# A change to a kernel

A Trainium2 kernel in raw Bass. Each change is traced through the code before it is run; then its result is given, and at the end why.

## The inputs

The reference program's inputs, by name, type and shape:

~~~text
x: float32 [2048, 128]
adj: int32 [2048, 2048]
L0_gnn_W: float32 [128, 128]
L0_gnn_b_W: float32 [128]
L0_gnn_a_vec: float32 [256]
L0_gnn_b_a: float32 [1]
L0_ffn_Wr: float32 [128, 64]
L0_ffn_br: float32 [64]
L0_ffn_W1: float32 [64, 128, 256]
L0_ffn_b1: float32 [64, 256]
L0_ffn_W2: float32 [64, 256, 128]
L0_ffn_b2: float32 [64, 128]
~~~

## The kernel

This version passes the check below. Parts that the changes do not touch are left out, as marked.

~~~python
from contextlib import ExitStack
import concourse.bass as bass
from concourse import mybir
def build(nc, x, adj, weights, biases, w1, b1, w2, b2, out):
    F32, BF16, I32, U32 = mybir.dt.float32, mybir.dt.bfloat16, mybir.dt.int32, mybir.dt.uint32
    ALU, ACT = mybir.AluOpType, mybir.ActivationFunctionType
    AX = mybir.AxisListType
    P = 128
    N, D = x.shape
    T = N // P
    E = b2.shape[0]
    HID = w2.shape[2] * P
    HB = HID // P
    TOPK = 2
    GRP = 4
    START = [0, 4, 8, 10, 12, 14, 15, T]
    NG = len(START) - 1
    SIZE = [START[q + 1] - START[q] for q in range(NG)]
    SLOT = [0, GRP, 0, 2, GRP, GRP + 2, GRP + 3]
    COUNTED = 2
    LAST = [START[q + 1] - 1 for q in range(NG)]
    PLACED = [(0, 0, 9), (0, 1, 10), (0, 2, 11), (0, 3, 11), (1, 4, 13), (1, 5, 13), (1, 6, 13), (1, 7, 15), (2, 8, 15), (2, 9, 15)]
    EARLY = 3
    NORMED = [(5 + 2 * i, 2 * i) for i in range(5)]
    LNS = [(t, t + 2) for t in range(0, T - 2, 2)] + [(T - 2, T - 1), (T - 1, T)]
    CB = 4
    ROW = D + 2
    ID_COL, GATE_COL = D, D + 1
    NB = TOPK * N // P + 1
    NG2 = (NB + 1) // 2
    STRIDE = N + 2
    DUMP = TOPK * N
    PAIRS = NB + E - 1
    UH, UY, UG = 4, 2, 8
    UW, RING, LATE = 4, 48, 4
    PACK = 4
    WORDS = -(-PAIRS // PACK)
    TAB = PACK * WORDS
    assert TOPK * E == P and TAB <= P and NB <= 64 and E <= 64
    EPS = 1e-5
    SLOPE = 0.2
    PENALTY = 2.0 ** 53
    HIGHEST = 3.0e38
    MAGIC = 1.5 * 2.0 ** 23
    ROUND = (P - 1) / (2.0 * P)
    AHEAD = 3
    ctx = ExitStack()
    with ctx:
        def sb(name, shape, dt=F32):
            return ctx.enter_context(nc.sbuf_tensor(name, shape, dt))
        def sem(name):
            return ctx.enter_context(nc.semaphore(name))
        table = nc.dram_tensor("table", (E * STRIDE + TOPK * P, ROW), I32, kind="Internal").ap()
        result = nc.dram_tensor("result", (DUMP + E + TOPK * P, D), F32, kind="Internal").ap()
        HEAD = 8
        arena = sb("arena", [P, HEAD * HID + 12 * N + 2 * T])
        def carver(at):
            def carve(width, *dims):
                view = arena[:, at[0]:at[0] + width]
                at[0] += width
                return view
            return carve
# ... lines 63 to 95 left out
        rows_in = sb("rows_in", [P, NG2, 2, ROW])
        rows_out = rows_in[:, 0:T, :, :]
        x2T = sb("x2T", [P, GRP * P])
        a2rep, bwrep, a2w = (x2T[:, k * P:(k + 1) * P] for k in range(3))
        ident = sb("ident", [P, P])
        before = sb("before", [P, P], BF16)
# ... lines 102 to 107 left out
        before_f, upto_f, upto_h = (sb(f"{k}_f", [E + 1, E]) for k in ("before", "upto", "upto_half"))
# ... lines 109 to 116 left out
        padrow = sb("padrow", [P, 1 + TOPK, ROW])
        first_row = sb("first_row", [E, 1])
        pad_at = sb("pad_at", [E, 1], I32)
        sidx = sb("sidx", [P, 1])
        halves = sb("halves", [E, 1])
        turn_e = sb("turn_e", [E, 1])
        edge = sb("edge", [E + 1, 1])
        mark = sb("mark", [E, 3])
        frac = sb("frac", [E, 1])
        num = sb("num", [E, 3])
        r_lo, r_hi, r_blk = (sb(f"r_{k}", [E + 1, TAB]) for k in ("lo", "hi", "blk"))
        r_slot, r_hot = (sb(f"r_{k}", [E, TAB]) for k in ("slot", "hot"))
        b1_s = sb("b1_s", [E, HID])
        pidx_i = sb("pidx_i", [P, 1], I32)
        pidx = sb("pidx", [P, 1])
        ids = sb("ids", [P, T, TOPK], I32)
        expo = sb("expo", [P, T])
        wts = sb("wts", [P, 2 * D + E + 4])
        w_s, wt_s, wr_s = wts[:, 0:D], wts[:, D:2 * D + 1], wts[:, 2 * D + 1:2 * D + 1 + E]
        a_s, bw_c = wts[:, 2 * D + 1 + E:2 * D + 3 + E], wts[:, 2 * D + 3 + E:2 * D + 4 + E]
        a_sum = sb("a_sum", [P, 1])
        bss = sb("bss", [P, D + 1 + E])
        hbias, br_s = bss[:, 0:D + 1], bss[:, D + 1:D + 1 + E]
        b2_s = sb("b2_s", [TOPK * E, D])
        st = sb("st", [P, T, 6])
        mv = sb("mv", [P, T, 2])
        ve = sb("ve", [P, T])
        rstd = sb("rstd", [P, T])
        ve2, rstd2 = ve, rstd
        total = sb("total", [P, T])
        spread = sb("spread", [P, T])
        off = sb("off", [P, D])
        tneg = sb("tneg", [P, T])
        r8 = sb("r8", [P, T])
        c_lo = sb("c_lo", [P, T])
        rinv = sb("rinv", [P, T])
        top8 = sb("top8", [P, GRP, 8])
        idx8 = sb("idx8", [P, GRP, 8], U32)
        idxf = sb("idxf", [P, T, TOPK])
        hot = sb("hot", [P, TOPK, 2 * GRP, E])
        both = sb("both", [P, 2 * GRP, E], BF16)
        cnt = sb("cnt", [P, COUNTED + 1, E], BF16)
        cnt_t = sb("cnt_t", [P, 2, E], BF16)
        rk = sb("rk", [P, TOPK, GRP, E])
        rank = sb("rank", [P, TOPK, GRP])
        pos = sb("pos", [P, T, TOPK], I32)
        gd = sb("gd", [P, T])
        ge = sb("ge", [P, T])
        gs = sb("gs", [P, T])
        gate = sb("gate", [P, TOPK, T])
        nm2 = sb("nm2", [P, T])
        bank = [ctx.enter_context(nc.psum_tensor(f"bank{i}", [P, 512], F32)) for i in range(8)]
        OB, M0, M1 = bank[4:6], bank[6], bank[7]
        LB, RB = [M0] * (NG - 2) + [bank[0], bank[1]], [M1] * (NG - 1) + [bank[2]]
        ends, coded, sides, b1_at = bank[0][0:E, 0:3], bank[4][0:1, 0:2 * WORDS], bank[5], bank[3][:, 0:HB * TAB]
        d_x = [sem(f"d_x{i}") for i in range(4)]
        d_wts = sem("d_wts")
        d_bss = sem("d_bss")
        d_bias = sem("d_bias")
        s_nm = sem("s_nm")
        s_xT3 = sem("s_xT3")
        d_w1 = sem("d_w1")
        d_w2 = sem("d_w2")
        d_late1 = [sem(f"d_late1_{i}") for i in range((E - RING) // LATE)]
        d_late2 = [sem(f"d_late2_{i}") for i in range((E - RING) // LATE)]
        d_adj = [sem(f"d_adj{i}") for i in range(4)]
        d_put = sem("d_put")
        d_tail = sem("d_tail")
        s_set = sem("s_set")
        s_rows = sem("s_rows")
        s_pad = sem("s_pad")
        s_half = sem("s_half")
        s_ids = sem("s_ids")
        s_const = sem("s_const")
        s_pool = sem("s_pool")
        s_prep = sem("s_prep")
        s_stat = sem("s_stat")
        s_rstd = sem("s_rstd")
        s_norm = sem("s_norm")
        s_norm3 = sem("s_norm3")
        s_lift = sem("s_lift")
        s_lifted = sem("s_lifted")
        s_xT = sem("s_xT")
        s_xTs = sem("s_xTs")
        s_wa = sem("s_wa")
        s_was = sem("s_was")
        s_tr = sem("s_tr")
        s_trs = sem("s_trs")
        s_h = sem("s_h")
        s_hs = sem("s_hs")
        s_pen = sem("s_pen")
        s_z = sem("s_z")
        s_s8 = sem("s_s8")
        s_rv = sem("s_rv")
        s_lo = sem("s_lo")
        s_low = sem("s_low")
        s_lk = sem("s_lk")
        s_pt = sem("s_pt")
        s_ea = sem("s_ea")
        s_o = sem("s_o")
        s_ri = sem("s_ri")
        s_x1 = sem("s_x1")
        s_spread = sem("s_spread")
        s_ve2 = sem("s_ve2")
        s_rstd2 = sem("s_rstd2")
        s_row = sem("s_row")
        s_x2t = sem("s_x2t")
        s_x2s = sem("s_x2s")
        s_lgp = sem("s_lgp")
        s_lg = sem("s_lg")
        s_dve = sem("s_dve")
        s_gd = sem("s_gd")
        s_ge = sem("s_ge")
        s_gate = sem("s_gate")
        s_both = sem("s_both")
        s_cnt = sem("s_cnt")
        s_rk = sem("s_rk")
        s_pos = sem("s_pos")
        s_comb = sem("s_comb")
        s_pl = sem("s_pl")
        s_ct = sem("s_ct")
        s_cts = sem("s_cts")
        s_b2 = sem("s_b2")
        s_base = sem("s_base")
        s_tp = sem("s_tp")
        s_tab = sem("s_tab")
        s_edge = sem("s_edge")
        s_num = sem("s_num")
        s_mark = sem("s_mark")
        s_frac = sem("s_frac")
        s_where = sem("s_where")
        s_step = sem("s_step")
        s_b1 = sem("s_b1")
        s_above = sem("s_above")
        s_gidx = sem("s_gidx")
        s_mask = sem("s_mask")
        s_zero = sem("s_zero")
        s_tri = sem("s_tri")
        e_g = [sem(f"e_g{i}") for i in range(UG)]
        e_w = sem("e_w")
        e_xt = sem("e_xt")
        e_xts = sem("e_xts")
        e_h = sem("e_h")
        e_ha = sem("e_ha")
        e_hb = sem("e_hb")
        e_y = sem("e_y")
        e_acc = sem("e_acc")
        e_gated = sem("e_gated")
        e_put = sem("e_put")
        e_last = sem("e_last")
        d_z = [sem(f"d_z{i}") for i in range(6)]
        s_f1 = sem("s_f1")
        s_f2 = sem("s_f2")
        d_out = sem("d_out")
        s_nm2 = sem("s_nm2")
        block = ctx.enter_context(nc.Block())
        def hp(p, b):
            return bank[2 * (p % 2) + b][:, 0:P]
        def yp(p):
            return bank[4 + p % UY][:, 0:D]
        def xp(b):
            return bank[6 + b % 2][:, 0:2 * P]
        def kept(q):
            return slice(SLOT[q], SLOT[q] + SIZE[q])
        def low(t):
            return low_r[:, t % 2, :]
        def load_words(engine, name, k, i0, i1):
            regs = [engine.alloc_register(f"{name}{i}") for i in range(i0, i1)]
            engine.load(regs, words[0:1, k, i0:i1])
            return [engine.snap(r, min_val=0, max_val=64 ** PACK - 1) for r in regs]
        def field(regs, p, most):
            return nc.s_assert_within(regs[p // PACK] // 64 ** (p % PACK) % 64, 0, most,
                                      skip_runtime_bounds_check_because="the table's numbers are in range by construction")
        def block_of(regs, p):
            return field(regs, p, NB - 1)
        def slot_of(regs, p):
            return field(regs, p, RING - 1)
        @block.sync
        def _(sp):
            xt = x.rearrange("(p t) d -> p t d", p=P)
            for c in range(4):
                sp.dma_start(xs[:, 4 * c:4 * c + 4, :], xt[:, 4 * c:4 * c + 4, :]).then_inc(d_x[c], 16)
            for k in range(TOPK):
                sp.dma_start(b2_s[k * E:(k + 1) * E, :], b2).then_inc(d_bias, 16)
            sp.dma_start(b1_s[:, :], b1).then_inc(d_bias, 16)
            for t in range(8, T):
                sp.wait_ge(s_lk, t - 3)
                e0, ne = (t - 8) * (RING // 8), RING // 8
                sp.dma_start(w2s[:, e0:e0 + ne, :, :], w2[:, e0:e0 + ne, :, :]).then_inc(d_w2, 16)
            for c in range(RING // HEAD):
                if c == 1:
                    sp.wait_ge(s_z, T)
                if c == RING // HEAD - 1:
                    sp.wait_ge(s_lk, T - 1)
                e0 = c * HEAD
                sp.dma_start(w1s[:, e0:e0 + HEAD, :], w1[:, e0:e0 + HEAD, :]).then_inc(d_w1, 16)
            for c in range((E - RING) // LATE):
                e0, u0 = RING + c * LATE, c * LATE
                done = NB + u0 + LATE - 1
                sp.wait_ge(e_w, done)
                sp.dma_start(w1s[:, u0:u0 + LATE, :], w1[:, e0:e0 + LATE, :]).then_inc(d_late1[c], 16)
                sp.wait_ge(e_y, done)
                sp.dma_start(w2s[:, u0:u0 + LATE, :, :], w2[:, e0:e0 + LATE, :, :]).then_inc(d_late2[c], 16)
            sp.wait_ge(e_put, 16 * NB)
            zt = result[0:DUMP, :].rearrange("(k p t) d -> p k t d", k=TOPK, p=P)
            for c in range(2):
                sp.dma_start(zl[:, 0, 8 * c:8 * c + 8, :], zt[:, 0, 8 * c:8 * c + 8, :]).then_inc(d_z[c], 16)
            for c in range(4):
                sp.dma_start(zl[:, 1, 4 * c:4 * c + 4, :], zt[:, 1, 4 * c:4 * c + 4, :]).then_inc(d_z[2 + c], 16)
            ot = out.rearrange("(p t) d -> p t d", p=P)
            for c in range(4):
                sp.wait_ge(s_f2, c + 1)
                sp.dma_start(ot[:, 4 * c:4 * c + 4, :], xs[:, 4 * c:4 * c + 4, :]).then_inc(d_out, 16)
            sp.wait_ge(d_out, 64)
        @block.gpsimd
        def _(pool):
            def link(ins, n=[0]):
                n[0] += 1
                ins.then_inc(s_pl, 1)
                pool.wait_ge(s_pl, n[0])
            def load(t):
                if t >= 4:
                    pool.wait_ge(s_pen, t - 3)
                pool.dma_start(adj_r[:, t % 4, :], adj[t * P:(t + 1) * P, :]).then_inc(d_adj[t % 4], 16)
            pool.memset(expo[:, :], -0.5)
            link(pool.memset(ident[:, :], 0.0))
            pool.affine_select(out=ident[:, :], in_=ident[:, :], compare_op=ALU.not_equal, fill=1.0,
                               base=0, pattern=[[-1, P]], channel_multiplier=1).then_inc(s_const, 1)
            pool.memset(h[:, :, D + 1:D + 2], 1.0).then_inc(s_pool, 1)
            link(pool.memset(ones[:, :], 1.0))
            pool.affine_select(out=before[:, :], in_=ones[:, :], compare_op=ALU.is_gt, fill=0.0,
                               base=0, pattern=[[1, P]], channel_multiplier=-1).then_inc(s_pool, 1)
            pool.affine_select(out=upto[:, :], in_=ones[:, :], compare_op=ALU.is_ge, fill=0.0,
                               base=0, pattern=[[1, P]], channel_multiplier=-1).then_inc(s_pool, 1)
            pool.iota(iota_i[:, :], pattern=[[1, P]], base=0, channel_multiplier=0)
            pool.iota(ids[:, :, :], pattern=[[1, T], [N, TOPK]], base=0, channel_multiplier=T)
            link(pool.iota(pidx_i[:, :], pattern=[[1, 1]], base=0, channel_multiplier=1))
            pool.tensor_copy(iota_p[:, :], iota_i[:, :])
            pool.tensor_copy(pidx[:, :], pidx_i[:, :])
            pool.tensor_copy(rows_out[:, :, :, ID_COL], ids[:, :, :])
            pool.memset(cnt[:, 0, :], 0.0).then_inc(s_pool, 1)
            load(0)
            for c in range(4):
                pool.wait_ge(s_stat, c + 1)
                ct = slice(4 * c, 4 * c + 4)
                pool.tensor_tensor(rstd[:, ct], ve[:, ct], expo[:, ct], ALU.pow).then_inc(s_rstd, 1)
                pool.wait_ge(s_rstd, c + 1)
                pool.tensor_tensor(nm2[:, ct], nm2[:, ct], rstd[:, ct], ALU.mult).then_inc(s_nm, 1)
                if c == 0:
                    load(1)
            load(2)
            load(3)
            def rstd_of(i):
                t0, t1 = LNS[i]
                pool.wait_ge(s_spread, t1)
                pool.tensor_scalar(nm2[:, t0:t1], total[:, t0:t1], -1.0 / D, None, ALU.mult)
                pool.tensor_scalar(ve2[:, t0:t1], spread[:, t0:t1], 1.0 / D ** 3, EPS, ALU.mult, ALU.add).then_inc(s_ve2, 1)
                pool.wait_ge(s_ve2, i + 1)
                pool.tensor_tensor(rstd2[:, t0:t1], ve2[:, t0:t1], expo[:, t0:t1], ALU.pow).then_inc(s_rstd2, 1)
                pool.wait_ge(s_rstd2, i + 1)
                pool.tensor_tensor(nm2[:, t0:t1], nm2[:, t0:t1], rstd2[:, t0:t1], ALU.mult).then_inc(s_nm2, 1)
            def counts(q):
                pool.wait_ge(s_both, q + 1)
                b = both[:, kept(q), :]
                acc = cnt[:, q, :]
                for g in range(SIZE[q] - 1):
                    link(pool.tensor_tensor(cnt_t[:, g % 2, :], acc, b[:, g, :], ALU.add))
                    acc = cnt_t[:, g % 2, :]
                pool.tensor_tensor(cnt[:, q + 1, :], acc, b[:, SIZE[q] - 1, :], ALU.add).then_inc(s_cnt, 1)
            def place(q, t):
                pool.wait_ge(s_pos, q + 1)
                for k in range(TOPK):
                    pool.indirect_dma_start(table[:, :], bass.IndirectOffsetOnAxis(pos[:, t, k:k + 1], 0),
                                            rows_out[:, t, k, :].bitcast(I32), None).then_inc(d_put, 16)
            load(4)
            pool.tensor_copy(before_f[0:E, :], before[0:E, 0:E])
            pool.tensor_copy(upto_f[0:E, :], upto[0:E, 0:E])
            pool.tensor_scalar(upto_h[0:E, :], upto[0:E, 0:E], 0.5, None, ALU.mult)
            pool.tensor_scalar(part[:, :], iota_p[0:E, :], -1.0 / P, ROUND, ALU.mult, ALU.add)
            pool.tensor_scalar(first_row[:, :], pidx[0:E, :], float(STRIDE), -0.5, ALU.mult, ALU.add)
            pool.memset(turn_e[:, :], -1.0)
            pool.iota(steps_i[:, 0:TAB], pattern=[[1, TAB]], base=int(MAGIC), channel_multiplier=-1)
            pool.iota(steps_i[:, TAB:TAB + NB], pattern=[[1, NB]], base=int(MAGIC), channel_multiplier=0)
            link(pool.iota(steps_i[:, TAB + NB:TAB + NB + NG2], pattern=[[P, NG2]], base=0, channel_multiplier=1))
            pool.affine_select(out=turn_e[:, :], in_=turn_e[:, :], compare_op=ALU.not_equal, fill=RING - 1.0,
                               base=1 - RING, pattern=[[1, 1]], channel_multiplier=1)
            pool.tensor_copy(steps[:, :], steps_i[:, :]).then_inc(s_tri, 1)
            pool.wait_ge(s_tri, 1)
            for s in range(T):
                for q, t, at in PLACED:
                    if s == at:
                        place(q, t)
                if s + 5 < T:
                    load(s + 5)
                if s >= 4 and s % 2 == 0:
                    rstd_of(s // 2 - 2)
                for q in range(COUNTED):
                    if s == LAST[q] + 5:
                        counts(q)
            rstd_of(6)
            rstd_of(7)
            for t in (10, 11):
                place(3, t)
            rstd_of(8)
            for q in range(4, NG):
                for t in range(START[q], START[q + 1]):
                    place(q, t)
            pool.wait_ge(s_rows, 1)
            pool.wait_ge(s_pad, 1)
            pool.indirect_dma_start(table[:, :], bass.IndirectOffsetOnAxis(pad_at[:, 0:1], 0),
                                    padrow[0:E, 0, :].bitcast(I32), None).then_inc(d_put, 16)
            pool.wait_ge(s_gidx, 1)
            pool.wait_ge(d_tail, 16)
            pool.wait_ge(d_put, 16 * (TOPK * T + 1))
            two_rows = table.rearrange("(r two) w -> r (two w)", two=2)
            for g in range(NG2):
                if g >= UG:
                    pool.wait_ge(e_g[g % UG], 16 * (g // UG))
                if g >= AHEAD:
                    pool.wait_ge(e_xt, g - AHEAD + 1)
                pool.indirect_dma_start(rows_in[:, g, :, :].rearrange("p j w -> p (j w)").bitcast(I32), None, two_rows,
                                        bass.IndirectOffsetOnAxis(gidx[:, g:g + 1], 0)).then_inc(e_g[g % UG], 16)
            pool.wait_ge(s_tab, 1)
            for b in range(NB):
                if b % (2 * UG) == 0 and b < 4 * UG:
                    pool.wait_ge(s_ids, b // (2 * UG) + 1)
                if b == NB - 1:
                    pool.wait_ge(e_last, 1)
                else:
                    pairs_through = pool.value_load(rtab[:, b:b + 1], min_val=1, max_val=PAIRS)
                    pool.wait_ge(e_acc, pairs_through)
                    pool.nop(nofuse=True)
                    pool.tensor_scalar(y_all[:, b, :], y_all[:, b, :], slot_gate[:, b:b + 1], None, ALU.mult).then_inc(e_gated, 1)
                    pool.wait_ge(e_gated, b + 1)
                pool.indirect_dma_start(result[:, :], bass.IndirectOffsetOnAxis(slot_id[:, b:b + 1], 0),
                                        y_all[:, b, :], None).then_inc(e_put, 16)
        @block.scalar
        def _(act):
            act.dma_start(wts[:, :], weights).then_inc(d_wts, 16)
            act.dma_start(bss[:, :], biases.to_broadcast([P, D + 1 + E])).then_inc(d_bss, 16)
            act.wait_ge(d_wts, 16)
            act.activation(a2rep[:, :], a_s[:, 1:2].to_broadcast([P, P]), ACT.Copy)
            act.activation(bwrep[:, :], bw_c[:, 0:1].to_broadcast([P, P]), ACT.Copy)
            act.activation(a_sum[:, :], a_s[:, 0:1], ACT.Identity, bias=a_s[:, 1:2]).then_inc(s_prep, 1)
            def scale(c):
                act.wait_ge(s_nm, c + 1)
                for t in range(4 * c, 4 * c + 4):
                    ins = act.activation(xh[:, t, :], xs[:, t, :], ACT.Identity, bias=nm2[:, t:t + 1], scale=rstd[:, t:t + 1])
                ins.then_inc(s_norm, 1)
            def trow_evac(b):
                act.wait_ge(s_tr, b + 1)
                act.activation(trow[:, 512 * b:512 * b + 512], bank[b][:, :], ACT.Copy, scale=-1.0).then_inc(s_trs, 1)
# ... lines 469 to 484 left out
            def h_evac(c):
                act.wait_ge(s_h, c + 1)
                act.activation(h[:, 2 * c:2 * c + 2, 0:D + 1],
                               bank[4 + c % 4][:, 0:2 * (D + 1)].rearrange("p (t d) -> p t d", t=2), ACT.Copy).then_inc(s_hs, 1)
            def slope(t0, t1):
                act.wait_ge(s_hs, t1 // 2)
                act.activation(s8[:, t0:t1], h[:, t0:t1, D], ACT.Identity, bias=lift[:, 0:1], scale=1.0 - SLOPE).then_inc(s_s8, 1)
# ... lines 492 to 510 left out
            def evac(t):
                for b in range(4):
                    for q in range(NG):
                        if b == 2 and q < EARLY and t == LAST[q] + 3:
                            route_a(q)
                    if t == T - 1 and b == 2:
                        deviation(T - 2)
                    act.wait_ge(s_pt, 4 * t + b + 1)
                    if t >= 2:
                        act.wait_ge(s_o, t - 1)
                    act.activation(pt_r[:, t % 2, CB * b:CB * b + CB, :].rearrange("p c i -> p (c i)"),
                                   bank[b][:, :], ACT.Exp, scale=-1.0).then_inc(s_ea, 1)
            def deviation(t):
                act.wait_ge(s_x1, t + 1)
                if t:
                    act.wait_ge(s_spread, t)
                act.activation(off[:, :], xs[:, t, :], ACT.Square, bias=total[:, t:t + 1], scale=-float(D),
                               accum_out=spread[:, t:t + 1]).then_inc(s_spread, 1)
            def norm(t):
                act.wait_ge(s_nm2, t // 2 + 1 if t < T - 1 else T // 2 + 1)
                act.activation(rows_out[:, t, :, 0:D],
                               xs[:, t, :].rearrange("p (k d) -> p k d", k=1).to_broadcast([P, TOPK, D]),
                               ACT.Identity, bias=nm2[:, t:t + 1], scale=rstd2[:, t:t + 1]).then_inc(s_row, 1)
            def route_a(q):
                act.wait_ge(s_x2t, q + 1)
                n = SIZE[q] * P
                act.activation(x2T[:, 0:n], LB[q][:, 0:n], ACT.Copy).then_inc(s_x2s, 1)
            def route_b(q):
                rows = slice(START[q], START[q + 1])
                act.wait_ge(s_gd, q + 1)
                act.activation(ge[:, rows], gd[:, rows], ACT.Exp).then_inc(s_ge, 1)
            for s in range(T):
                scores(s)
# ... lines 544 to 549 left out
                for at, t in NORMED:
                    if s == at:
                        norm(t)
                        norm(t + 1)
                for q in range(EARLY):
                    if s == LAST[q] + 5:
                        route_b(q)
                if s == T - 1:
# ... lines 558 to 582 left out
            def x_evac(g):
                act.wait_ge(e_xt, g + 1)
                act.activation(xT_all[:, 2 * P * g:2 * P * g + 2 * P].rearrange("p (h j i) -> p h j i", h=2, j=2),
                               xp(g).rearrange("p (j h i) -> p h j i", h=2, j=2), ACT.Copy).then_inc(e_xts, 1)
            def relu(p):
                act.wait_ge(e_h, p + 1)
                act.activation(hT[:, p % UH, 0, :], hp(p, 0), ACT.Relu, bias=b1p[:, 0, p:p + 1]).then_inc(e_ha, 1)
            def fetch(p):
                if RING <= p < E and (p - RING) % LATE == 0:
                    act.wait_ge(d_late1[(p - RING) // LATE], 16)
                if p >= UW:
                    act.wait_ge(e_h, p - UW + 1)
                u = slot_of(slots, p)
                act.activation(w1u[:, p % UW, :], w1s[:, bass.ds(u, 1), :].rearrange("p e h -> p (e h)"), ACT.Copy).then_inc(e_w, 1)
# ... lines 597 to 614 left out
        def _(dve):
            chain = [0]
            def link(ins):
                chain[0] += 1
                ins.then_inc(s_dve, 1)
                dve.wait_ge(s_dve, chain[0])
            def stats(c):
                dve.wait_ge(d_x[c], 16)
                for t in range(4 * c, 4 * c + 4):
                    ins = dve.bn_stats(st[:, t, :], xs[:, t, :])
                link(ins)
                for t in range(4 * c, 4 * c + 4):
                    ins = dve.bn_aggr(mv[:, t, :], st[:, t, :])
                link(ins)
                dve.tensor_scalar(nm2[:, 4 * c:4 * c + 4], mv[:, 4 * c:4 * c + 4, 0], -1.0, None, ALU.mult)
                dve.tensor_scalar(ve[:, 4 * c:4 * c + 4], mv[:, 4 * c:4 * c + 4, 1], EPS, None, ALU.add).then_inc(s_stat, 1)
            def xT_evac(b):
                dve.wait_ge(s_xT, b + 1)
                dve.tensor_copy(xhT[:, 512 * b:512 * b + 512], bank[b][:, :]).then_inc(s_xTs, 1)
# ... lines 634 to 647 left out
            dve.wait_ge(s_set, 1)
            dve.tensor_scalar(sidx[0:P // 2, :], pidx[0:P // 2, :], 2.0, None, ALU.mult)
            dve.tensor_scalar(sidx[P // 2:P, :], pidx[P // 2:P, :], 2.0, 1.0 - P, ALU.mult, ALU.add)
            for into in (r_lo, r_hi, r_blk):
                dve.tensor_copy(into[E:E + 1, :], iota_p[E:E + 1, 0:TAB])
            for k in range(1 + TOPK):
                ins = dve.tensor_scalar(padrow[:, k, ID_COL:ID_COL + 1], pidx[:, :], float(DUMP + (E + (k - 1) * P if k else 0)), None, ALU.add)
            ins.then_inc(s_rows, 1)
            for c in range(4):
                stats(c)
            def penalty(t):
                dve.wait_ge(d_adj[t % 4], 16 * (t // 4 + 1))
                if t >= 2:
                    dve.wait_ge(s_z, t - 1)
                dve.tensor_scalar(pen[:, t % 2, :], adj_r[:, t % 4, :], 0, PENALTY, ALU.is_le, ALU.mult).then_inc(s_pen, 1)
            def scores(t):
                if t == 0:
                    dve.wait_ge(s_trs, 4)
                if t >= 3:
                    dve.wait_ge(s_pt, 4 * (t - 2))
                dve.wait_ge(s_pen, t + 1)
                dve.tensor_tensor_reduce(out=z_r[:, t % 3, :], in0=pen[:, t % 2, :], in1=trow[:, :], scale=1.0,
                                         scalar=HIGHEST, op0=ALU.add, op1=ALU.min, accum_out=tneg[:, t:t + 1]).then_inc(s_z, 1)
            def leaky(t):
                dve.wait_ge(s_low, t + 1)
                z = z_r[:, t % 3, :]
                dve.scalar_tensor_tensor(z, z, tneg[:, t:t + 1], low(t), ALU.subtract, ALU.min).then_inc(s_lk, 1)
            def residual(t):
                dve.wait_ge(s_o, t + 1)
                dve.reciprocal(rinv[:, t:t + 1], OB[t % 2][:, D + 1:D + 2]).then_inc(s_ri, 1)
                dve.wait_ge(s_ri, t + 1)
                if t == 0:
                    dve.wait_ge(s_lifted, 1)
                dve.scalar_tensor_tensor(xs[:, t, :], OB[t % 2][:, 0:D], rinv[:, t:t + 1], xs[:, t, :],
                                         ALU.mult, ALU.add, accum_out=total[:, t:t + 1]).then_inc(s_x1, 1)
            def top2(q):
                n = SIZE[q]
                dve.wait_ge(s_lgp, q + 1)
                for g in range(n):
                    ins = dve.max(top8[:, g, :], LB[q][:, E * g:E * g + E])
                link(ins)
                rows = slice(START[q], START[q + 1])
                dve.tensor_tensor(gd[:, rows], top8[:, 0:n, 1], top8[:, 0:n, 0], ALU.subtract).then_inc(s_gd, 1)
                for g in range(n):
                    ins = dve.max_index(idx8[:, g, :], top8[:, g, :], LB[q][:, E * g:E * g + E])
                ins.then_inc(s_lg, 1)
                dve.wait_ge(s_lg, q + 1)
                link(dve.tensor_copy(idxf[:, rows, :], idx8[:, 0:n, 0:TOPK]))
                if q >= COUNTED:
                    dve.wait_ge(s_cnt, min(q // 2, COUNTED))
                link(dve.tensor_tensor(hot[:, :, kept(q), :],
                                       iota_e[:, :].rearrange("p (k g e) -> p k g e", k=1, g=1).to_broadcast([P, TOPK, n, E]),
                                       idxf[:, rows, :].rearrange("p g (k e) -> p k g e", e=1).to_broadcast([P, TOPK, n, E]), ALU.is_equal))
                dve.tensor_tensor(both[:, kept(q), :], hot[:, 0, kept(q), :], hot[:, 1, kept(q), :], ALU.add).then_inc(s_both, 1)
            def place(q):
                n = SIZE[q]
                rows = slice(START[q], START[q + 1])
                dve.wait_ge(s_ge, q + 1)
                link(dve.tensor_scalar(gs[:, rows], ge[:, rows], 1.0, None, ALU.add))
                link(dve.reciprocal(gate[:, 0, rows], gs[:, rows]))
                dve.tensor_tensor(gate[:, 1, rows], ge[:, rows], gate[:, 0, rows], ALU.mult).then_inc(s_gate, 1)
                dve.wait_ge(s_rk, q + 1)
                link(dve.tensor_tensor(rk[:, :, 0:n, :],
                                       RB[q][:, 0:n * E].rearrange("p (k g e) -> p k g e", k=1, g=n).to_broadcast([P, TOPK, n, E]),
                                       hot[:, :, kept(q), :], ALU.mult))
                link(dve.tensor_reduce(rank[:, :, 0:n], rk[:, :, 0:n, :], AX.X, ALU.add))
                dve.wait_ge(s_gate, q + 1)
                dve.tensor_copy(rows_out[:, rows, :, GATE_COL], gate[:, :, rows].rearrange("p k g -> p g k"))
                dve.scalar_tensor_tensor(pos[:, rows, :].rearrange("p g k -> p k g"), idxf[:, rows, :].rearrange("p g k -> p k g"), float(STRIDE),
                                         rank[:, :, 0:n], ALU.mult, ALU.add).then_inc(s_pos, 1)
            def base(q):
                dve.wait_ge(s_b2, q + 1)
                xq = xs[:, 4 * q:4 * q + 4, :].rearrange("p g d -> p (g d)")
                dve.tensor_tensor(xq, xq, bank[q][:, :], ALU.add).then_inc(s_base, 1)
            xT_evac(0)
            penalty(0)
            dve.wait_ge(s_nm, 4)
            for t in range(12, T):
                ins = dve.tensor_scalar(xh[:, t, :], xs[:, t, :], rstd[:, t:t + 1], nm2[:, t:t + 1], ALU.mult, ALU.add)
            ins.then_inc(s_norm3, 1)
            xT_evac(1)
            xT_evac(2)
            penalty(1)
            dve.wait_ge(s_norm, 3)
            dve.wait_ge(s_norm3, 1)
            for c in range(4):
                xc = xs[:, 4 * c:4 * c + 4, :]
                ins = dve.tensor_tensor(xc, xc, hbias[:, 0:D].rearrange("p (t d) -> p t d", t=1).to_broadcast([P, 4, D]), ALU.add)
            ins.then_inc(s_lifted, 1)
            scores(0)
            for s in range(1, T):
                scores(s)
                if s + 1 < T:
                    penalty(s + 1)
                if s >= 3:
                    residual(s - 3)
                for q in range(EARLY):
                    if s == LAST[q] + 5:
                        top2(q)
                leaky(s - 1)
                for q in range(EARLY):
                    if s == LAST[q] + 5:
                        place(q)
            leaky(T - 1)
            residual(T - 3)
            top2(3)
            residual(T - 2)
            place(3)
            top2(4)
            place(4)
            residual(T - 1)
            top2(5)
            place(5)
            top2(6)
            place(6)
            c_e, side_e, w_e = (num[:, k:k + 1] for k in range(3))
            first_e, last_e, last_g = (mark[:, k:k + 1] for k in range(3))
            dve.wait_ge(s_tri, 1)
            dve.wait_ge(s_rows, 1)
            dve.wait_ge(s_tp, 1)
            dve.tensor_scalar(halves[:, :], M0[0:E, 0:1], 0.5, MAGIC, ALU.mult, ALU.add).then_inc(s_half, 1)
            dve.tensor_scalar(pad_at[:, :], M0[0:E, 0:1], first_row[:, :], None, ALU.add).then_inc(s_pad, 1)
            dve.wait_ge(s_half, 1)
            dve.tensor_scalar(edge[0:E, :], halves[:, :], MAGIC, 2.0 / P, ALU.subtract, ALU.mult).then_inc(s_edge, 1)
            dve.tensor_scalar(c_e, halves[:, :], 2.0, -2.0 * MAGIC, ALU.mult, ALU.add)
            dve.tensor_scalar(side_e, halves[:, :], 2.0, P - 2.0 * MAGIC, ALU.mult, ALU.add)
            dve.tensor_scalar(w_e, halves[:, :], -1.0, MAGIC + STRIDE // 2, ALU.mult, ALU.add).then_inc(s_num, 1)
            dve.wait_ge(s_tp, 2)
            dve.tensor_scalar(mark[:, :], ends, MAGIC, None, ALU.add).then_inc(s_mark, 1)
            dve.wait_ge(s_mark, 1)
            dve.wait_ge(s_num, 1)
            dve.scalar_tensor_tensor(frac[:, :], last_g, MAGIC, ends[:, 2:3], ALU.subtract, ALU.subtract).then_inc(s_frac, 1)
            dve.tensor_scalar(w_later, block_at[:, 0:NG2], last_g, w_e, ALU.is_gt, ALU.mult)
            dve.tensor_scalar(w_here, block_at[:, 0:NG2], last_g, w_e, ALU.is_equal, ALU.mult)
            dve.tensor_scalar(w_done, block_at, last_e, None, ALU.is_ge)
            dve.wait_ge(s_frac, 1)
            dve.tensor_scalar(in_block, part[:, :], frac[:, :], None, ALU.is_le).then_inc(s_where, 1)
            dve.tensor_scalar(r_blk[0:E, :], pair_of, last_e, None, ALU.is_gt)
            dve.tensor_scalar(r_slot[:, :], pair_of, last_e, turn_e[:, :], ALU.is_gt, ALU.mult).then_inc(s_step, 1)
            dve.wait_ge(s_step, 1)
            dve.tensor_scalar(r_lo[0:E, :], pair_of, last_e, side_e, ALU.is_gt, ALU.mult)
            dve.tensor_scalar(r_hi[0:E, :], pair_of, first_e, c_e, ALU.is_ge, ALU.mult)
            dve.scalar_tensor_tensor(r_hot[:, :], pair_of, first_e, r_blk[0:E, :], ALU.is_ge, ALU.subtract).then_inc(s_step, 1)
            dve.wait_ge(s_tp, 3)
            dve.tensor_tensor(gidx, M1[:, 0:NG2], slot_at, ALU.add).then_inc(s_gidx, 1)
            dve.scalar_tensor_tensor(rtab, iota_b[0:1, :], 1.0, M1[0:1, P:P + NB], ALU.add, ALU.add)
            dve.wait_ge(s_tp, 4)
            dve.tensor_copy(words, coded.rearrange("p (k i) -> p k i", k=2)).then_inc(s_tab, 1)
            dve.wait_ge(s_tp, 5)
            lo, hi = (sides[:, k * P:k * P + TAB] for k in range(2))
            dve.tensor_scalar(above, lo, sidx[:, :], None, ALU.is_le).then_inc(s_above, 1)
            dve.wait_ge(s_above, 1)
            dve.scalar_tensor_tensor(mask, hi, sidx[:, :], above, ALU.is_gt, ALU.mult).then_inc(s_mask, 1)
            dve.wait_ge(s_mask, 1)
            def relu(p):
                dve.wait_ge(e_h, p + 1)
                dve.tensor_scalar(hT[:, p % UH, 1, :], hp(p, 1), b1p[:, 1, p:p + 1], 0.0, ALU.add, ALU.max).then_inc(e_hb, 1)
            def gather(p, b):
                dve.wait_ge(e_y, p + 1)
                if p:
                    dve.wait_ge(e_acc, p)
                y = y_all[:, bass.ds(b, 1), :].rearrange("p b d -> p (b d)")
                dve.scalar_tensor_tensor(y, yp(p), mask[:, p:p + 1], y, ALU.mult, ALU.add).then_inc(e_acc, 1)
            dve.wait_ge(s_zero, 2)
            dve.wait_ge(s_tab, 1)
            blocks = load_words(dve, "dve_b", 0, 0, WORDS)
            dve.wait_ge(s_b1, 1)
            relu(0)
            relu(1)
            for p in range(PAIRS):
                if p + 2 < PAIRS:
                    relu(p + 2)
                gather(p, block_of(blocks, p))
                if p < TOPK * T:
                    t, k = p // TOPK, p % TOPK
                    ins = dve.tensor_scalar(comb[:, t, k, :], iota_e, idxf[:, t, k:k + 1], gate[:, k, t:t + 1], ALU.is_equal, ALU.mult)
                    if p == TOPK * T - 1:
                        ins.then_inc(s_comb, 1)
                for n, (p0, g0, g1) in enumerate(((2 * UG, 0, UG), (NB, UG, NG2))):
                    if p == p0:
                        dve.wait_ge(e_xt, g1)
                    if p0 <= p < p0 + 4:
                        u, j = (p - p0) // 2, (p - p0) % 2
                        at, to = slice(u * P // 2, (u + 1) * P // 2), slice(j * P // 2, (j + 1) * P // 2)
                        dve.tensor_copy(slot_id[to, 2 * g0 + u:2 * g1:2], rows_in[at, g0:g1, j, ID_COL])
                        ins = dve.tensor_copy(slot_gate[to, 2 * g0 + u:2 * g1:2], rows_in[at, g0:g1, j, GATE_COL])
                        if p == p0 + 3:
                            ins.then_inc(s_ids, 1)
            dve.wait_ge(s_ids, 2)
            dve.wait_ge(e_acc, PAIRS)
            dve.tensor_scalar(y_all[:, NB - 1, :], y_all[:, NB - 1, :], slot_gate[:, NB - 1:NB], None, ALU.mult).then_inc(e_last, 1)
            for q in range(4):
                base(q)
            dve.wait_ge(s_base, 4)
            for c in range(2):
                dve.wait_ge(d_z[c], 16)
                ct = slice(8 * c, 8 * c + 8)
                dve.tensor_tensor(xs[:, ct, :], zl[:, 0, ct, :], xs[:, ct, :], ALU.add).then_inc(s_f1, 1)
            for c in range(4):
                dve.wait_ge(d_z[2 + c], 16)
                dve.wait_ge(s_f1, c // 2 + 1)
                ct = slice(4 * c, 4 * c + 4)
                dve.tensor_tensor(xs[:, ct, :], zl[:, 1, ct, :], xs[:, ct, :], ALU.add).then_inc(s_f2, 1)
        @block.tensor
        def _(pe):
            pe.wait_ge(s_prep, 1)
            pe.matmul(bank[4][:, 0:P], w_s[:, :], a2rep[:, :], start=True, stop=True)
            pe.matmul(bank[5][:, 0:1], w_s[:, :], a_s[:, 0:1], start=True, stop=True)
            pe.matmul(bank[6][:, 0:1], bwrep[:, :], a_sum[:, :], start=True, stop=True).then_inc(s_wa, 1)
            pe.wait_ge(s_const, 1)
            def turn_x(b):
                if b < 3:
                    pe.wait_ge(s_norm, b + 1)
                else:
                    pe.wait_ge(s_norm3, 1)
                for c in range(CB):
                    ins = pe.transpose(bank[b][:, P * c:P * c + P], xh[:, CB * b + c, :], ident[:, :])
                ins.then_inc(s_xT, 1)
            def xT_ready(b):
                if b < 3:
                    pe.wait_ge(s_xTs, b + 1)
                else:
                    pe.wait_ge(s_xT3, 1)
            def scores_row(b):
                xT_ready(b)
                pe.matmul(bank[b][:, :], a2w[:, :], xhT[:, 512 * b:512 * b + 512], start=True, stop=True).then_inc(s_tr, 1)
            def project(b):
                xT_ready(b)
                for c in (2 * b, 2 * b + 1):
                    if c >= 4:
                        pe.wait_ge(s_hs, c - 3)
                    for j in range(2):
                        t = 2 * c + j
                        ins = pe.matmul(bank[4 + c % 4][:, j * (D + 1):(j + 1) * (D + 1)], xhT[:, P * t:P * t + P],
                                        wt_s[:, :], start=True, stop=True)
                    ins.then_inc(s_h, 1)
# ... lines 884 to 894 left out
            def turn(t):
                pe.wait_ge(s_lk, t + 1)
                for b in range(4):
                    if t == 0:
                        pe.wait_ge(s_trs, b + 1)
                    else:
                        pe.wait_ge(s_ea, 4 * (t - 1) + b + 1)
                    for c in range(CB):
                        j = CB * b + c
                        ins = pe.transpose(bank[b][:, P * c:P * c + P], z_r[:, t % 3, P * j:P * j + P], ident[:, :])
                    ins.then_inc(s_pt, 1)
            def attend(t):
                if t >= 2:
                    pe.wait_ge(s_x1, t - 1)
                for q in range(EARLY):
                    if t == LAST[q] + 3:
                        route_a(q)
                if t == T - 2:
# ... lines 913 to 915 left out
                for j in range(T):
                    b = j // CB
                    for q in range(EARLY):
                        if j == T // 4 and t == LAST[q] + 3:
                            route_b(q)
                    if t == T - 1 and j == 8:
# ... lines 922 to 928 left out
            def route_a(q):
                pe.wait_ge(s_row, START[q + 1])
                if q >= NG - 2:
                    pe.wait_ge(s_ea, 4 * T)
                elif q >= 1:
                    pe.wait_ge(s_lg, q)
                for g in range(SIZE[q]):
                    ins = pe.transpose(LB[q][:, P * g:P * g + P], rows_out[:, START[q] + g, 0, 0:D], ident[:, :])
                ins.then_inc(s_x2t, 1)
            def route_b(q):
                pe.wait_ge(s_x2s, q + 1)
                n = SIZE[q]
                pe.matmul(LB[q][:, 0:n * E].rearrange("p (g e) -> p g e", g=n), ones_f[0:1, :],
                          br_s[0:1, :].rearrange("p (g e) -> p g e", g=1).to_broadcast([1, n, E]), start=True, stop=False)
                for g in range(n):
                    ins = pe.matmul(LB[q][:, E * g:E * g + E], x2T[:, P * g:P * g + P], wr_s[:, :], start=False, stop=g == n - 1)
                ins.then_inc(s_lgp, 1)
            def earlier(q):
                c = min(q, COUNTED)
                return [cnt[:, c, :]] + [both[:, SLOT[p] + j, :] for p in range(c, q) for j in range(SIZE[p])]
            def route_c(q):
# ... lines 950 to 954 left out
                for g in range(SIZE[q]):
                    rows = [(before, both[:, SLOT[q] + g, :])]
                    rows += [(ones, c) for c in earlier(q)]
                    rows += [(ones, both[:, SLOT[q] + j, :]) for j in range(g)]
                    for n, (lt, r) in enumerate(rows):
                        ins = pe.matmul(RB[q][:, E * g:E * g + E], lt[:, :], r, start=(n == 0), stop=(n == len(rows) - 1))
                ins.then_inc(s_rk, 1)
            for s in range(T):
                for q in range(EARLY):
                    if s == LAST[q] + 4:
                        route_c(q)
                turn(s)
# ... lines 967 to 1006 left out
            def take(g):
                pe.wait_ge(e_g[g % UG], 16 * (g // UG + 1))
                if g >= 2:
                    pe.wait_ge(e_xts, g - 1)
                for j in range(2):
                    ins = pe.transpose(xp(g)[:, j * P:(j + 1) * P], rows_in[:, g, j, 0:D], ident[:, :])
                ins.then_inc(e_xt, 1)
            def up(p):
                pe.wait_ge(e_w, p + 1)
                pe.wait_ge(e_xts, min(p, NB - 1) // 2 + 1)
                if p >= 2:
                    pe.wait_ge(e_ha, p - 1)
                    pe.wait_ge(e_hb, p - 1)
                column = block_of(blocks, p) * P
                for b in range(HB):
                    ins = pe.matmul(hp(p, b), w1u[:, p % UW, P * b:P * b + P], xT_all[:, bass.ds(column, P)], start=True, stop=True)
                ins.then_inc(e_h, 1)
            def down(p):
                if RING <= p < E and (p - RING) % LATE == 0:
                    pe.wait_ge(d_late2[(p - RING) // LATE], 16)
                u = slot_of(slots, p)
                pe.wait_ge(e_ha, p + 1)
                pe.wait_ge(e_hb, p + 1)
                if p >= UY:
                    pe.wait_ge(e_acc, p - UY + 1)
                for b in range(HB):
                    ins = pe.matmul(yp(p), hT[:, p % UH, b, :], w2s[:, bass.ds(u, 1), b, :].rearrange("p e d -> p (e d)"),
                                    start=(b == 0), stop=(b == HB - 1))
                ins.then_inc(e_y, 1)
# ... lines 1036 to 1063 left out
def kernel(**inputs):
# ... lines 1065 to 1072 left out
    arrays = {
        "x": a["x"],
        "adj": tiled,
        "weights": np.concatenate([w, w.T, np.zeros((d, 1), w.dtype), a["L0_ffn_Wr"], av.T, a["L0_gnn_b_W"][:, None]], axis=1),
        "biases": np.concatenate([a["L0_gnn_b_W"], a["L0_gnn_b_a"], a["L0_ffn_br"]])[None, :],
        "w1": a["L0_ffn_W1"].transpose(1, 0, 2),
        "b1": a["L0_ffn_b1"],
# ... lines 1080 to 1084 left out
    aps = [nc.dram_tensor(f"in_{k}", v.shape, mybir.dt.from_np(v.dtype), kind="ExternalInput").ap() for k, v in arrays.items()]
    out = nc.dram_tensor("out", a["x"].shape, mybir.dt.float32, kind="ExternalOutput").ap()
# ... lines 1087 to 1090 left out
~~~

## The check

Each version is built for the chip and then run in the instruction-level simulator with its race detector on. The run must end, and the outputs must be finite and agree with the reference within bounds. A version can fail by a data race, a semaphore race, a deadlock, NaN or inf, wrong values, a read of memory that it has not written, or a refusal by the build. The simulator fills memory that was never written with NaN and refuses most reads of bytes that still belong to an earlier tile. The race detector takes semaphore waits and drains, with what follows from them, as order. Queue order serves between TensorE's matmuls and transposes, except in the row-tile case below; on another engine it does not order a compute instruction's write after an earlier compute instruction's read, whatever the distance. It also counts as data races, when nothing orders them, two engines on one PSUM bank and 32-partition quadrant, reads included; two matmuls from different row tiles of one tiling mode into one bank and quadrant; and two Pool instructions in which different Q7 cores both read or both write the same 16 partitions, the cores being counted from each operand's start partition. A wait on an engine's compute instruction covers its earlier compute instructions. Most reads of SBUF or PSUM bytes last written under another tensor's name are refused, padding included.

## Change 1, to the kernel above

~~~diff
--- before.py
+++ after.py
@@ -163,6 +163,7 @@
         gd = sb("gd", [P, T])
         ge = sb("ge", [P, T])
         gs = sb("gs", [P, T])
+        minus = sb("minus", [P, T])
         gate = sb("gate", [P, TOPK, T])
         nm2 = sb("nm2", [P, T])
         bank = [ctx.enter_context(nc.psum_tensor(f"bank{i}", [P, 512], F32)) for i in range(8)]
@@ -228,6 +229,7 @@
         s_gd = sem("s_gd")
         s_ge = sem("s_ge")
         s_gate = sem("s_gate")
+        s_inv = sem("s_inv")
         s_both = sem("s_both")
         s_cnt = sem("s_cnt")
         s_rk = sem("s_rk")
@@ -339,6 +341,7 @@
                     pool.wait_ge(s_pen, t - 3)
                 pool.dma_start(adj_r[:, t % 4, :], adj[t * P:(t + 1) * P, :]).then_inc(d_adj[t % 4], 16)
             pool.memset(expo[:, :], -0.5)
+            pool.memset(minus[:, :], -1.0)
             link(pool.memset(ident[:, :], 0.0))
             pool.affine_select(out=ident[:, :], in_=ident[:, :], compare_op=ALU.not_equal, fill=1.0,
                                base=0, pattern=[[-1, P]], channel_multiplier=1).then_inc(s_const, 1)
@@ -383,6 +386,15 @@
                     link(pool.tensor_tensor(cnt_t[:, g % 2, :], acc, b[:, g, :], ALU.add))
                     acc = cnt_t[:, g % 2, :]
                 pool.tensor_tensor(cnt[:, q + 1, :], acc, b[:, SIZE[q] - 1, :], ALU.add).then_inc(s_cnt, 1)
+            def gates(q):
+                rows = slice(START[q], START[q + 1])
+                pool.wait_ge(s_ge, q + 1)
+                link(pool.tensor_scalar(gs[:, rows], ge[:, rows], 1.0, None, ALU.add))
+                pool.tensor_tensor(gate[:, 0, rows], gs[:, rows], minus[:, rows], ALU.pow).then_inc(s_inv, 1)
+                pool.wait_ge(s_inv, q + 1)
+                pool.tensor_tensor(gate[:, 1, rows], ge[:, rows], gate[:, 0, rows], ALU.mult).then_inc(s_gate, 1)
+                pool.wait_ge(s_gate, q + 1)
+                link(pool.tensor_copy(rows_out[:, rows, :, GATE_COL], gate[:, :, rows].rearrange("p k g -> p g k")))
             def place(q, t):
                 pool.wait_ge(s_pos, q + 1)
                 for k in range(TOPK):
@@ -413,6 +425,9 @@
                 for q in range(COUNTED):
                     if s == LAST[q] + 5:
                         counts(q)
+                for q in range(EARLY):
+                    if s == LAST[q] + 5:
+                        gates(q)
             rstd_of(6)
             rstd_of(7)
             for t in (10, 11):
@@ -702,17 +717,19 @@
             def place(q):
                 n = SIZE[q]
                 rows = slice(START[q], START[q + 1])
-                dve.wait_ge(s_ge, q + 1)
-                link(dve.tensor_scalar(gs[:, rows], ge[:, rows], 1.0, None, ALU.add))
-                link(dve.reciprocal(gate[:, 0, rows], gs[:, rows]))
-                dve.tensor_tensor(gate[:, 1, rows], ge[:, rows], gate[:, 0, rows], ALU.mult).then_inc(s_gate, 1)
+                if q >= EARLY:
+                    dve.wait_ge(s_ge, q + 1)
+                    link(dve.tensor_scalar(gs[:, rows], ge[:, rows], 1.0, None, ALU.add))
+                    link(dve.reciprocal(gate[:, 0, rows], gs[:, rows]))
+                    dve.tensor_tensor(gate[:, 1, rows], ge[:, rows], gate[:, 0, rows], ALU.mult).then_inc(s_gate, 1)
                 dve.wait_ge(s_rk, q + 1)
                 link(dve.tensor_tensor(rk[:, :, 0:n, :],
                                        RB[q][:, 0:n * E].rearrange("p (k g e) -> p k g e", k=1, g=n).to_broadcast([P, TOPK, n, E]),
                                        hot[:, :, kept(q), :], ALU.mult))
                 link(dve.tensor_reduce(rank[:, :, 0:n], rk[:, :, 0:n, :], AX.X, ALU.add))
-                dve.wait_ge(s_gate, q + 1)
-                dve.tensor_copy(rows_out[:, rows, :, GATE_COL], gate[:, :, rows].rearrange("p k g -> p g k"))
+                if q >= EARLY:
+                    dve.wait_ge(s_gate, q + 1)
+                    dve.tensor_copy(rows_out[:, rows, :, GATE_COL], gate[:, :, rows].rearrange("p k g -> p g k"))
                 dve.scalar_tensor_tensor(pos[:, rows, :].rearrange("p g k -> p k g"), idxf[:, rows, :].rearrange("p g k -> p k g"), float(STRIDE),
                                          rank[:, :, 0:n], ALU.mult, ALU.add).then_inc(s_pos, 1)
             def base(q):
~~~

### Trace

1. The diff, in order:
- `minus`, a new [P, T] fp32 SBUF tensor.
- `s_inv`, a new semaphore.
- A Pool memset of `minus`, before the linked memset of `ident`.
- Pool `gates(q)`. It reads `ge`, `gs`, `minus` and `gate`, writes `gs`, `gate` and `rows_out[..., GATE_COL]`, increments `s_pl`, `s_inv` and `s_gate`, and waits on `s_ge`, `s_pl`, `s_inv` and `s_gate`.
- Calls to `gates` for q = 0, 1, 2 at s = 8, 12, 14.
- In DVE `place(q)`, the gate arithmetic and column copy, with their waits on `s_ge` and `s_gate`, now run only for q >= 3.

2. Operands and space. `minus` adds 64 bytes per partition. The new Pool operands are all SBUF fp32 with start partition 0, so each core stays on its own 16 partitions and PSUM is not touched. Pool already runs a `tensor_tensor` with `ALU.pow` for `rstd`. `ge` is an exp of a non-positive difference, so `gs` lies in (1, 2] and its power -1 is finite and equals the reciprocal to rounding.

3. Is `minus` written before `gates(0)` reads it? The memset is followed by `link(pool.memset(ident...))`, whose wait covers earlier Pool instructions. Inside `gates`, `gs` is closed by the link on `s_pl`, `gate[:, 0]` by `wait_ge(s_inv, q + 1)`, and `gate[:, 1]` by `wait_ge(s_gate, q + 1)`, provided that last count really means Pool's own product. Step 8 examines this.

4. Does the scatter see the gate column? PLACED starts group 0 at s = 9, group 1 at s = 13 and group 2 at s = 15, while the gates run at 8, 12 and 14. The column copy is linked, so Pool has waited for it before issuing those DMAs. Row data and `pos` still come under `wait_ge(s_pos, q + 1)`. ACT's `norm` writes columns 0:D only, and ID_COL is separate. This use holds.

5. Deadlock on `s_ge`? At s = 8 Pool has issued load(13) and run rstd_of(2). ACT reaches route_b(0) in s = 8 after norm(2) and norm(3), which need `s_nm2` = 2, given at Pool s = 6. Group 1: ACT at s = 11 runs norm(6) and norm(7), needing count 4 from Pool s = 10. Group 2: ACT at s = 13 needs count 5 from Pool s = 12, where rstd_of(4) stands before gates(1). All loads through 15 are issued by s = 10. `counts(0)` and `counts(1)` already wait for the same DVE steps. No cycle appears in the printed lines.

6. What did the removed DVE waits protect? The rank path uses `s_rk` and links, and neither `rk`, `rank` nor `pos` depends on the gate. The later DVE reads of `gate` for `comb` in groups 0 to 2 now cross engines. DVE first passes `dve.wait_ge(s_gate, 4)` in place(3). Before that wait DVE can have contributed only one increment, so 4 needs all three Pool increments as well. These reads are ordered, and `ge` slices are disjoint by group.

7. Counts of `s_gate`. Pool contributes three increments for q = 0, 1, 2 and DVE contributes four for q = 3 to 6. DVE waits at 4, 5, 6 and 7, each needing every increment issued so far. Pool waits at 1, 2 and 3. The semaphore formerly had one writer and now has two, so Pool's third wait needs a closer look.

8. Can DVE's q = 3 increment arrive before Pool's q = 2 increment? If so, `s_gate` reads 2 + 1 = 3, and Pool's `wait_ge(s_gate, 3)` passes while its own product `gate[:, 1, 8:10]` may be unfinished. DVE's increment follows these waits: top2(3) on `s_lgp` 4, residual(14) on `s_o` 15, and `s_ge` 4. Tracing back, PE route_a(3) needs `s_row` 12, that is norm(10) and norm(11), which need `s_nm2` 6. That value comes from rstd_of(5), since s // 2 - 2 = 5 at s = 14. In the Pool loop body `rstd_of` comes before `gates`, so at s = 14 the sixth `s_nm2` increment precedes gates(2) and orders nothing of it.

9. Other chains from Pool into DVE place(3): top2(3) waits on `s_cnt` min(3 // 2, 2) = 1, given at s = 8. Adjacency loads ended at s = 10. `s_rk` 4 is waited after the DVE gate increment. `s_ge` 4 is ACT's, after `s_gd` 4, which is DVE's. `s_inv` is waited by Pool alone. None of these follows gates(2).

10. One indirect chain remains: if ACT runs norm(12) before route_b(3), it waits on `s_nm2` 7 from rstd_of(6), which Pool issues after gates(2). ACT's order for the tail stands in lines 558 to 582, left out, and cannot be read. Printed dependencies do not require that order: group 3 needs only rows 10 and 11.

11. Do gates(0) and gates(1) have the same fault? Their waits are 1 and 2. The order of Pool's own increments is closed by its waits, so the DVE increment would have to overtake these too. DVE place(3) depends on `s_nm2` 6 from Pool s = 14, after both gates at 8 and 12 have finished their waits. These two close, and only the third is open.

12. Weighing. Data movement, operand rules and blocking order hold. The finding is that `s_gate` is incremented by Pool and by DVE, and Pool's wait for 3 can be met by two Pool increments plus DVE's fourth-group one, with no printed line ordering that one after Pool's wait. The resulting read of `gate` in the column copy would be a data race as a consequence, but the ambiguous wait comes first. The forecast is a semaphore race, with a pass possible if the unseen ACT tail places norm(12) ahead of route_b(3).

Verdict before the run: it fails with a semaphore race (chance of passing: 32 in 100).

### Result

The version failed with a semaphore race.

~~~text
SemaphoreRace: DVE (I-3182) increments semaphore 170:s_gate from 3 to 4 and is not ordered after Pool (I-328)'s wait for it >= 3, which can be met by Pool (I-326) (incremented it to 3) and also by this update: on hardware the wait may pass after either.
~~~

## Trying a fix

Step 8 found it: Pool's I-328 is `gates(2)` waiting for `s_gate` >= 3, I-326 its product, and I-3182 the product of DVE `place(3)`, here taking the count from 3 to 4. Pool's wait needs a semaphore that only Pool increments.

~~~diff
--- before.py
+++ after.py
@@ -722,5 +722,5 @@
                     link(dve.tensor_scalar(gs[:, rows], ge[:, rows], 1.0, None, ALU.add))
                     link(dve.reciprocal(gate[:, 0, rows], gs[:, rows]))
-                    dve.tensor_tensor(gate[:, 1, rows], ge[:, rows], gate[:, 0, rows], ALU.mult).then_inc(s_gate, 1)
+                    link(dve.tensor_tensor(gate[:, 1, rows], ge[:, rows], gate[:, 0, rows], ALU.mult))
                 dve.wait_ge(s_rk, q + 1)
                 link(dve.tensor_tensor(rk[:, :, 0:n, :],
@@ -729,5 +729,4 @@
                 link(dve.tensor_reduce(rank[:, :, 0:n], rk[:, :, 0:n, :], AX.X, ALU.add))
                 if q >= EARLY:
-                    dve.wait_ge(s_gate, q + 1)
                     dve.tensor_copy(rows_out[:, rows, :, GATE_COL], gate[:, :, rows].rearrange("p k g -> p g k"))
                 dve.scalar_tensor_tensor(pos[:, rows, :].rearrange("p g k -> p k g"), idxf[:, rows, :].rearrange("p g k -> p k g"), float(STRIDE),
@@ -828,4 +827,5 @@
             dve.wait_ge(s_zero, 2)
             dve.wait_ge(s_tab, 1)
+            dve.wait_ge(s_gate, EARLY)
             blocks = load_words(dve, "dve_b", 0, 0, WORDS)
             dve.wait_ge(s_b1, 1)
~~~

`s_gate` now counts only Pool's three products, so no DVE update can meet Pool's waits. DVE closes its own product through `s_dve`, and its wait for `EARLY` orders the `comb` reads of groups 0 to 2. The scatters keep `s_pos`. No space is added. The risks are a left-out waiter on the old count of `s_gate`, and a second fault hidden by the first; both look small. Chance of passing: 88 in 100.

The patched version passed the check.

The pass confirms that separating Pool's count from DVE's cures the fault (the patched version was not run on a chip). It does not show that `dve.wait_ge(s_gate, EARLY)` is needed; no run tested it alone. DVE now waits for its product before it waits for `s_rk`, not after the rank is reduced. "Pool's wait needs a semaphore that only Pool increments" is too strong: ordering DVE's increment after Pool's wait, or after the three products that it counts, would also serve.

## Why change 1 failed

By the check's rule, an increment that a wait for at least a count did not count is safe if it is ordered after the wait or after the increments that the wait counted. DVE's fourth-group increment had neither order. Before change 1, in the printed lines, DVE alone incremented and awaited `s_gate`, each wait following its own product.

Harm on a chip is unclear (not run). An early pass would let Pool's column copy follow the product without its completion wait. Both start at partition 0, so each core reads only its own partitions, and the stale read that the Trainium skill's GPSIMD Engine Reference reports as measured concerns a different core's partitions.

The trace in hindsight. Steps 7 and 8 decided it and hold: two engines increment the semaphore, and `rstd_of(5)` stands ahead of `gates(2)`. Step 6 matters for the repair: its count of 4 ordered the `comb` reads of groups 0 to 2, an order that the patched version supplies separately.

Step 10 rested on left-out lines ("cannot be read"), and the pass allowed in step 12 hung on it; the result settles that no such order protects the wait. Step 12's data race on `gate` is not shown by the message. The patched version passed, so it holds no second fault that the check finds.

To carry over. When part of a semaphore's increments moves to a second engine, check for each wait whether the other engine's increment could help to meet it in place of one that it means to count, and trace whether that increment is ordered after the wait or after the increments that the wait counts. When splitting the semaphore, find the reads that the old combined count ordered.
